# A change to a kernel

A Trainium2 kernel in raw Bass for eight cores. Each change is traced through the code before it is run; then its result is given, and at the end why.

## The inputs

The reference program's inputs, by name, type and shape, before any split over the cores:

~~~text
L0_attn_x: float32 [8, 512, 128]
L0_attn_Wq: float32 [128, 128]
L0_attn_bq: float32 [128]
L0_attn_Wk: float32 [128, 128]
L0_attn_bk: float32 [128]
L0_attn_Wv: float32 [128, 128]
L0_attn_bv: float32 [128]
L0_attn_Wo: float32 [128, 128]
L0_attn_bo: float32 [128]
L0_ffn_g1: float32 [128]
L0_ffn_be1: float32 [128]
L0_ffn_mix_w: float32 [128, 128]
L0_ffn_mix_b: float32 [128]
L0_ffn_g2: float32 [128]
L0_ffn_be2: float32 [128]
L0_ffn_router_w: float32 [128, 8]
L0_ffn_w1: float32 [8, 128, 512]
L0_ffn_b1: float32 [8, 512]
L0_ffn_w2: float32 [8, 512, 128]
L0_ffn_b2: float32 [8, 128]
L0_c: float32 [8, 128]
L0_wmod: float32 [128, 768]
L1_attn_phase: float32 [4, 128]
L1_attn_Wq: float32 [128, 512]
L1_attn_bq: float32 [512]
L1_attn_Wk: float32 [128, 512]
L1_attn_bk: float32 [512]
L1_attn_Wv: float32 [128, 512]
L1_attn_bv: float32 [512]
L1_attn_Wo: float32 [512, 128]
L1_attn_bo: float32 [128]
L1_ffn_Wqkv: float32 [6, 128, 3072]
L1_ffn_q_scale: float32 [6, 64]
L1_ffn_k_scale: float32 [6, 64]
L1_ffn_Wo: float32 [6, 1024, 128]
L1_ffn_ln_g: float32 [6, 128]
L1_ffn_ln_b: float32 [6, 128]
L1_ffn_W1: float32 [6, 128, 682]
L1_ffn_b1: float32 [6, 682]
L1_ffn_W2: float32 [6, 341, 128]
L1_ffn_b2: float32 [6, 128]
L1_c: float32 [8, 128]
L1_wmod: float32 [128, 768]
~~~

## The kernel

This version passes the check below. Parts that the changes do not touch are left out, as marked.

~~~python
from contextlib import ExitStack
import numpy as np
import concourse.bass as bass
from concourse import mybir
F32 = mybir.dt.float32
BF16 = mybir.dt.bfloat16
ACT = mybir.ActivationFunctionType
ALU = mybir.AluOpType
AX_X = mybir.AxisListType.X
CORES = 8
B, T, D = 1, 512, 128
P = 128
TT = T // P
# ... lines 14 to 16 left out
BANK = 512
# ... lines 18 to 89 left out
    def __init__(self, core, ctx, source, target, scale, shift, bank=None):
        self.S, self.source, self.target, self.scale, self.shift = core, source, target, scale, shift
        self.before = core.normed
# ... lines 93 to 129 left out
    nc, S = core.nc, core
    x_loaded, square_loaded, cond_loaded, weights_loaded, rest_loaded = (
        core.sem(n) for n in ("x_loaded", "square_loaded", "cond_loaded", "weights_loaded", "rest_loaded"))
    S.wmod_loaded = [core.sem(f"wmod{l}_loaded") for l in range(2)]
    turned, taken, silu_ready, mod_done, w_turned = (
        core.sem(n) for n in ("x_turned", "x_taken", "silu_ready", "mod_done", "w_turned"))
# ... lines 136 to 161 left out
                for i, n in enumerate(("L0_attn_bq", "L0_attn_bk")):
                    pool.dma_start(S.bq[:, i:i + 1], column(A[n])).then_inc(weights_loaded, 16)
            @block.tensor
            def _(pe):
                pe.wait_ge(square_loaded, 16)
                pe.wait_ge(x_loaded, 16)
                for c in range(TT):
                    tr = pe.transpose(px[:, c // 2, P * (c % 2):P * (c % 2) + P], xt[:, c, :], S.ident[:, :])
                    if c % 2:
                        tr.then_inc(turned, 1)
                for i in range(HALVES):
                    pe.wait_ge(taken, i + 1)
                    norm.center(pe, i)
                for i in range(HALVES):
                    norm.mean(pe, i)
                pe.wait_ge(silu_ready, 1)
                pe.wait_ge(S.wmod_loaded[0], 16)
                for j in range(2):
                    mm = modulation(core, pe, pm[:, j:j + 1], 0, j)
                mm.then_inc(mod_done, 1)
                pe.wait_ge(weights_loaded, 16 * NWEIGHTS)
                for i in range(4):
                    tr = pe.transpose(pw[:, 0, P * i:P * i + P], w4[:, i, :], S.ident[:, :])
                tr.then_inc(w_turned, 1)
                for i in range(2):
                    pe.matmul(pw[:, 1, P * i:P * i + P], w4[:, i, :], S.swap0[:, :], start=True, stop=True)
                pe.matmul(pw[:, 1, 2 * P:2 * P + 2], S.swap0[:, :], S.bq[:, 0:2], start=True, stop=True).then_inc(w_turned, 1)
            @block.scalar
            def _(act):
                act.dma_start(S.square[:, :, :].rearrange("p n m -> p (n m)"), C["square"]).then_inc(square_loaded, 16)
                act.preload_act_table_set("silu_and_others")
                act.wait_ge(cond_loaded, 32)
                act.activation(silu[:, :], cond[:, :], ACT.Silu).then_inc(silu_ready, 1)
                for i in range(HALVES):
                    norm.square(act, i)
                act.preload_act_table_set("natural_log_exp_and_others")
                act.wait_ge(S.constants_set, 2)
                for i in range(HALVES):
                    norm.rstd(act, i)
                act.wait_ge(w_turned, 1)
                act.activation(S.w0[:, 0:4, :].rearrange("p n m -> p (n m)"), pw[:, 0, :], ACT.Identity)
                act.wait_ge(rest_loaded, 16 * NREST)
            @block.vector
            def _(dve):
                dve.memset(S.eps[:, :], EPS).then_inc(S.constants_set, 1)
                dve.memset(S.half_range[:, :], float(0.5 * np.log(LN_RANGE))).then_inc(S.constants_set, 1)
                for i in range(HALVES):
                    dve.wait_ge(turned, i + 1)
                    dve.tensor_copy(half_of(S.xr)(i), px[:, i, 0:HT]).then_inc(taken, 1)
                dve.wait_ge(mod_done, 1)
                dve.tensor_copy(S.mod[:, 0, 0, :], pm[:, 0:1]).then_inc(S.mod_step, 1)
                dve.tensor_scalar(S.mod[:, 0, 1, :], pm[:, 1:2], 1.0, None, ALU.add).then_inc(S.mod_step, 1)
                dve.wait_ge(S.mod_step, 2)
                for i in range(HALVES):
                    norm.apply(dve, i)
                dve.wait_ge(w_turned, 2)
                dve.tensor_copy(S.w0[:, 4:6, :].rearrange("p n m -> p (n m)"), pw[:, 1, 0:2 * P])
                dve.tensor_copy(S.bq[:, 2:4], pw[:, 1, 2 * P:2 * P + 2])
def modulation(core, pe, out, l, j):
    return pe.matmul(out, core.wmod[:, l, P * j:P * j + P], core.silu[:, l:l + 1], start=True, stop=True)
def finish_modulation(core, dve):
    S, raw = core, core.mod_raw
    n = 2
    def ordered(ins):
        nonlocal n
        n += 1
        ins.then_inc(S.mod_step, 1)
        dve.wait_ge(S.mod_step, n)
    for l, j in ((0, 3), (1, 0), (1, 3)):
        dve.tensor_copy(S.mod[:, l, j, :], raw[:, l, j:j + 1])
    for l, j in ((0, 4), (1, 1), (1, 4)):
        dve.tensor_scalar(S.mod[:, l, j, :], raw[:, l, j:j + 1], 1.0, None, ALU.add)
    for j in (2, 5):
        sign, size = S.gate_sign[:, :], S.gate_size[:, :]
        ordered(dve.tensor_scalar(sign, raw[:, :, j], 0.0, 2.0, ALU.is_ge, ALU.mult))
        ordered(dve.tensor_scalar(sign, sign, 1.0, None, ALU.subtract))
        ordered(dve.scalar_tensor_tensor(out=size, in0=raw[:, :, j], scalar=-1.0, in1=raw[:, :, j], op0=ALU.mult, op1=ALU.max))
        ordered(dve.tensor_scalar(size, size, 0.25, None, ALU.max))
        ordered(dve.tensor_tensor(S.mod[:, :, j, 0], sign, size, ALU.mult))
def attention0(core, loads, load_mask):
# ... lines 242 to 248 stand in the diff
    GH = 4
    NG = H0 // GH
    GS = GH * TT
    NP = 3
    KR = NP * NP * HD0
    KM = KR + NP
    NPT = 3 * QB
    LAG = GS + 8
    RING, MAXB = 5, 3
    score_bank = [MAXB + n % (RING - MAXB) for n in range(NS - LAG)]
    score_bank += [n % RING for n in range(LAG)]
    HEADS = [slice(0, GH), slice(GH, H0)]
    LAYS = [1, NP]
    stacked = [[core.sem(f"a0_stacked_{'qk'[x]}{part}") for part in range(2)] for x in range(2)]
    with ExitStack() as ctx:
        ta, tb, qk, rest = (core.sb(ctx, "a0_" + n, [P, 2, T]) for n in ("ta", "tb", "qk", "rest"))
        pt = core.sb(ctx, "a0_pt", [P, NPT, T])
        scratch = [nc.dram_tensor("a0_scratch_q", (NP, HD0, H0, T), BF16, kind="Internal").ap().rearrange("i d h t -> d i h t"),
                   nc.dram_tensor("a0_scratch_k", (HD0, NP, H0, T), BF16, kind="Internal").ap()]
        parts = core.sb(ctx, "a0_parts", [P, 2, NP, T], BF16)
        ones = core.sb(ctx, "a0_ones", [NP, T], BF16)
        qs = core.sb(ctx, "a0_stacked", [P, 2, H0, T], BF16)
        vv = core.sb(ctx, "a0_v", [P, TT, H0, 32])
        mx = core.sb(ctx, "a0_max", [P, NG, TT, GH])
        low = core.sb(ctx, "a0_low", [P, 2, TT, GH], BF16)
        rem = core.sb(ctx, "a0_rem", [P, TT, GH])
        mparts = core.sb(ctx, "a0_maxparts", [P, TT, NP, GH])
        rc = core.sb(ctx, "a0_rsum", [P, TT, GH])
        gated_bias = core.sb(ctx, "a0_gated_bias", [P, 1])
        on = tb[:, 0, :].rearrange("p (c m) -> p c m", c=TT)
        of, os_, mb = ta[:, 0, :], qk, parts[0:NP * GH, 0, 0:2, :]
        ring = core.ps(ctx, "a0_ring", [P, RING, BANK])
        og = core.ps(ctx, "a0_og", [P, 2, BANK])
        t1 = core.ps(ctx, "a0_turned", [P, BANK])
        def spill(eng, x, spilled):
            for i, step in enumerate((2, 4, 5)):
                eng.wait_ge(sm["parts_step"], 5 * x + step)
                eng.dma_start(scratch[x][:, i].rearrange("d h t -> h d t"), parts[:, x, i, :]).then_inc(sm[spilled], 16)
            eng.wait_ge(sm[spilled], 16 * NP)
        def lay(eng, x, part):
            heads = HEADS[part]
            cols = slice(T * heads.start, T * heads.stop)
            to = qs[0:KR, x, heads, :].rearrange("p h t -> p (h t)")
            if x == 0:
                rows = scratch[x].rearrange("d i h t -> (i d) (h t)")[:, cols]
                eng.dma_start(to, rows.unsqueeze(1).broadcast_to([NP * HD0, NP, rows.shape[1]])).then_inc(stacked[x][part], 16)
            else:
                rows = scratch[x].rearrange("d i h t -> (d i) (h t)")[:, cols]
                for i in range(NP):
                    eng.dma_start(to[NP * HD0 * i:NP * HD0 * (i + 1), :], rows).then_inc(stacked[x][part], 16)
        with nc.Block() as block:
            def head_of(n):
# ... lines 301 to 306 stand in the diff
                pool.memset(vv[:, :, :, HD0:HD0 + 1].rearrange("p c h m -> p c (h m)"), 1.0).then_inc(sm["zeroed"], 1)
# ... lines 308 to 313 stand in the diff
                sp.wait_ge(stacked[1][0], 16 * LAYS[1])
                lay(sp, 0, 1)
                for g in range(NG):
                    sp.wait_ge(sm["rows_taken"], g + 1)
                    for i in range(NP):
                        sp.dma_start(qs[KR + i:KR + i + 1, 0, GH * g:GH * (g + 1), :],
                                     mb[GH * i:GH * (i + 1), g % 2, :]).then_inc(sm["rows_ready"], 16)
                loads(sp)
            @block.tensor
            def _(pe):
                def project(i):
                    pe.matmul(ring[:, i, :], S.w0[:, (0, 4, 1, 5)[i], :], S.h[:, 0, :], start=True,
                              stop=True).then_inc(sm["projected"], 1)
                def values():
                    for c in range(TT):
                        mm = pe.matmul(t1[:, P * c:P * c + P], S.h[:, 0, P * c:P * c + P], S.w0[:, 2, :], start=True, stop=True)
                    mm.then_inc(sm["v_done"], 1)
                def turn_maxima(g):
                    pe.wait_ge(sm["part_step"], 6 * (g + 1))
                    if g:
                        pe.wait_ge(sm["rows_taken"], g)
                    else:
                        pe.wait_ge(sm["v_ready"], 1)
                    if g >= 2:
                        pe.wait_ge(sm["onorm_step"], 2 * (g - 1))
                    for c in range(TT):
                        tr = pe.transpose(t1[0:NP * GH, P * c:P * c + P], mparts[:, c, :, :].rearrange("p i j -> p (i j)"),
                                          S.ident[:, :])
                    tr.then_inc(sm["maxt_done"], 1)
                def turn_out(g):
                    pe.wait_ge(sm["o_ready"], g + 1)
                    if g:
                        pe.wait_ge(sm["onorm_step"], 2 * g)
                    pe.wait_ge(sm["rows_taken"], min(g + 2, NG))
                    for c in range(TT):
                        tr = pe.transpose(t1[:, P * c:P * c + P], os_[:, g % 2, P * c:P * c + P], S.ident[:, :])
                    tr.then_inc(sm["ot_done"], 1)
                def turn_normed():
                    pe.wait_ge(sm["onorm_step"], 2 * NG)
                    pe.wait_ge(sm["rows_taken"], NG)
                    for c in range(TT):
                        tr = pe.transpose(t1[:, P * c:P * c + P], on[:, c, :], S.ident[:, :])
                    tr.then_inc(sm["of_done"], 1)
                def project_out():
                    pe.wait_ge(sm["of_ready"], 1)
                    pe.matmul(t1[:, :], S.w0[:, 3, :], of[:, :], start=True, stop=True).then_inc(sm["y_done"], 1)
                def largest(n):
                    if n % NS in (0, GS):
                        for x in range(2):
# ... lines 363 to 374 stand in the diff
                    if before:
# ... lines 376 to 382 stand in the diff
                    if q == 0:
                        pe.wait_ge(sm["v_ready"], 1)
                    if c == 0 and g == 1:
                        pe.wait_ge(sm["mod_taken"], 1)
                    if c == 0 and g >= 2:
                        pe.wait_ge(sm["o_ready"], g - 1)
                    for n in range(QB * q, QB * q + QB):
                        j = n % GH
                        pe.wait_ge(sm["exp_done"], n + 1)
                        pe.matmul(og[32 * j:32 * j + 32, g % 2, :], vv[:, c, GH * g + j, :], pt[:, n % NPT, :],
                                  start=(c == 0), stop=(c == TT - 1)).then_inc(sm["pv_done"], 1)
                for i in range(4):
                    project(i)
                values()
                for l in range(2):
                    pe.wait_ge(S.wmod_loaded[l], 16)
                    for j in range(2 if l == 0 else 0, 6):
                        mm = modulation(core, pe, og[:, 1, 6 * l + j:6 * l + j + 1], l, j)
                mm.then_inc(sm["mod_done"], 1)
                pe.wait_ge(sm["rope_step"], 4)
                for step in range(NS + LAG):
                    if step < NS:
                        largest(step)
                    n = step - LAG
                    if n >= 0:
                        scores(n)
                        if n % QB == QB - 1 and n > QB:
                            weighted(n // QB - 1)
                        if n % GS == 7 and n > GS:
                            turn_out(n // GS - 1)
                    if step >= GS and step % GS == 2 and step // GS <= NG:
                        turn_maxima(step // GS - 1)
                weighted(NS // QB - 1)
                turn_out(NG - 1)
                turn_normed()
                project_out()
            @block.scalar
            def _(act):
                def exp(n):
                    act.wait_ge(sm["st_done"], n + 1)
                    if n >= NPT:
                        act.wait_ge(sm["pv_done"], n - NPT + 1)
                    act.activation(pt[:, n % NPT, :], ring[:, score_bank[n], :], ACT.Exp, scale=float(HD0) ** -0.5).then_inc(sm["exp_done"], 1)
                def take_maxima(g):
                    act.wait_ge(sm["maxt_done"], g + 1)
                    if g >= 2:
                        act.wait_ge(sm["rows_ready"], (g - 1) * 16 * NP)
                    act.activation(mb[:, g % 2, :], t1[0:NP * GH, :], ACT.Identity).then_inc(sm["rows_taken"], 1)
                def copy_out(g):
                    act.wait_ge(sm["pv_done"], GS * (g + 1))
# ... lines 433 to 438 stand in the diff
                for step in range(GS, NS + LAG):
                    if step % GS == 2 and step // GS <= NG:
                        take_maxima(step // GS - 1)
                    n = step - LAG
                    if n >= 0:
                        exp(n)
                        if n % GS == 4 and n > GS:
                            copy_out(n // GS - 1)
                copy_out(NG - 1)
                act.wait_ge(sm["of_done"], 1)
                act.activation(of[:, :], t1[:, :], ACT.Identity).then_inc(sm["of_ready"], 1)
            @block.vector
            def _(dve):
                def rope(i):
                    table, to = ((S.cos0, ta), (S.sin0, tb))[i % 2]
                    at = 2 * (i % 2) + i // 2
                    dve.wait_ge(sm["projected"], i + 1)
                    dve.scalar_tensor_tensor(out=to[:, i // 2, :], in0=ring[:, i, :], scalar=S.bq[:, at:at + 1], in1=table[:, :],
                                             op0=ALU.add, op1=ALU.mult).then_inc(sm["rope_step"], 1)
                def split(x):
                    n = 5 * x
                    def ordered(ins):
                        nonlocal n
                        n += 1
                        ins.then_inc(sm["parts_step"], 1)
                        if n % 5:
                            dve.wait_ge(sm["parts_step"], n)
                    dve.wait_ge(sm["rope_step"], 2 * x + 2)
                    ordered(dve.tensor_tensor(qk[:, x, :], ta[:, x, :], tb[:, x, :], ALU.add))
                    ordered(dve.tensor_copy(parts[:, x, 0, :], qk[:, x, :]))
                    ordered(dve.tensor_tensor(rest[:, x, :], qk[:, x, :], parts[:, x, 0, :], ALU.subtract))
                    ordered(dve.tensor_copy(parts[:, x, 1, :], rest[:, x, :]))
                    ordered(dve.tensor_tensor(parts[:, x, 2, :], rest[:, x, :], parts[:, x, 1, :], ALU.subtract))
                def add_bias():
                    dve.wait_ge(sm["v_done"], 1)
                    dve.wait_ge(sm["zeroed"], 2)
                    dve.tensor_tensor(vv[:, :, :, 0:HD0], t1[:, :].rearrange("p (c h d) -> p c h d", c=TT, h=H0),
                                      S.bv0[:, :].rearrange("p (h d) -> p h d", h=H0).unsqueeze(1).broadcast_to([P, TT, H0, HD0]),
                                      ALU.add).then_inc(sm["v_ready"], 1)
                def maximum(n):
                    h, c = n // TT, n % TT
                    dve.wait_ge(sm["score_done"], n + 1)
                    dve.tensor_reduce(mx[:, h // GH, c, h % GH:h % GH + 1], ring[:, n % MAXB, :], AX_X, ALU.max,
                                      negate=True).then_inc(sm["max_ready"], 1)
                def split_maxima(g):
                    n = 6 * g
                    def ordered(ins):
                        nonlocal n
                        n += 1
                        ins.then_inc(sm["part_step"], 1)
                        if n % 6:
                            dve.wait_ge(sm["part_step"], n)
                    dve.wait_ge(sm["max_ready"], GS * (g + 1))
                    if g:
                        dve.wait_ge(sm["maxt_done"], g)
                    ordered(dve.tensor_copy(low[:, 0, :, :], mx[:, g, :, :]))
                    ordered(dve.tensor_copy(mparts[:, :, 0, :], low[:, 0, :, :]))
                    ordered(dve.tensor_tensor(rem[:, :, :], mx[:, g, :, :], mparts[:, :, 0, :], ALU.subtract))
                    ordered(dve.tensor_copy(low[:, 1, :, :], rem[:, :, :]))
                    ordered(dve.tensor_copy(mparts[:, :, 1, :], low[:, 1, :, :]))
                    ordered(dve.tensor_tensor(mparts[:, :, 2, :], rem[:, :, :], mparts[:, :, 1, :], ALU.subtract))
                def normalize(g):
                    t = t1[:, :].rearrange("p (c j m) -> p c j m", c=TT, j=GH)
                    o = on[:, :, GH * HD0 * g:GH * HD0 * (g + 1)].rearrange("p c (j d) -> p c j d", j=GH)
                    dve.wait_ge(sm["ot_done"], g + 1)
                    dve.reciprocal(rc[:, :, :], t[:, :, :, HD0]).then_inc(sm["onorm_step"], 1)
                    dve.wait_ge(sm["onorm_step"], 2 * g + 1)
                    dve.tensor_tensor(o, t[:, :, :, 0:HD0], rc[:, :, :].unsqueeze(3).broadcast_to([P, TT, GH, HD0]),
                                      ALU.mult).then_inc(sm["onorm_step"], 1)
                dve.memset(ones[:, :], 1.0).then_inc(sm["ones_set"], 1)
                rope(0)
                rope(1)
                split(0)
                rope(2)
                rope(3)
                split(1)
                add_bias()
                dve.wait_ge(sm["mod_done"], 1)
                dve.tensor_copy(S.mod_raw[:, :, :].rearrange("p l j -> p (l j)")[:, 2:12], og[:, 1, 2:12]).then_inc(sm["mod_taken"], 1)
                dve.wait_ge(sm["mod_taken"], 1)
# ... lines 519 to 531 left out
                dve.wait_ge(sm["y_done"], 1)
# ... lines 533 to 536 left out
    nc, S = core.nc, core
# ... lines 538 to 587 left out
def experts_stage(core, attention, later_loads, cast, rw, b1, b2, low, loaded, w1, w2):
    nc, S = core.nc, core
    FC = F0 // P
    sm = {n: core.sem("ex_" + n) for n in ("logits biases_taken step route_exp turned taken zeroed h_done h_ready y_done c_done "
                                           "c_ready y_ready acc_ready summed").split()}
    ROUTE = 19
    with ExitStack() as ctx:
# ... lines 595 to 607 left out
        py = core.ps(ctx, "ex_py", [P, 2, BANK])
# ... lines 609 to 612 left out
        with nc.Block() as block:
# ... lines 614 to 617 left out
            def _(pe):
# ... lines 619 to 637 left out
                def down(e):
# ... lines 639 to 644 left out
                    mm.then_inc(sm["y_done"], 1)
# ... lines 646 to 662 left out
            def _(act):
                def hidden(e):
                    if e >= 2:
                        act.wait_ge(sm["y_done"], e - 1)
# ... lines 667 to 690 left out
            def _(pool):
                pool.memset(parts[:, :, :], 0.0).then_inc(sm["zeroed"], 1)
# ... lines 693 to 699 left out
            def _(dve):
# ... lines 701 to 731 left out
                dve.wait_ge(sm["zeroed"], 1)
# ... lines 733 to 742 left out
                for e in range(E0):
                    if e < E0 - 1:
                        dve.wait_ge(sm["y_done"], e + 1)
# ... lines 746 to 748 left out
                    if e == E0 - 1:
# ... lines 750 to 752 left out
                        dve.wait_ge(sm["y_done"], E0)
# ... lines 754 to 760 left out
    nc, S = core.nc, core
# ... lines 762 to 769 left out
        S.experts_loaded, gains, cast = core.sem("experts_loaded"), core.sem("gains_loaded"), core.sem("pick_loaded")
# ... lines 771 to 792 left out
class Attention1:
    def __init__(self, core, ctx):
        self.core = core
# ... lines 796 to 848 left out
    def run(self):
        nc, S, me = self.core.nc, self.core, self
        bqk, trig, tbias = self.bqk, self.trig, self.tbias
        sem = {n: S.sem("a1_" + n) for n in (
            "bias_turned projected queries_ready keys_ready scored values_done values_ready maxima_ready centered "
            "exp_done totals_ready rtotals_ready weights_ready weights_turned turned_ready weighed output_ready out_done "
            "bias_gated stream_biased").split()}
# ... lines 856 to 860 left out
        with ExitStack() as ctx:
# ... lines 862 to 867 left out
            ring = S.ps(ctx, "a1_ring", [P, 4, BANK])
# ... lines 869 to 873 left out
            with nc.Block() as block:
# ... lines 875 to 885 left out
                def _(pe):
                    def project(h, k):
# ... lines 888 to 890 left out
                        pe.matmul(ring[:, 2 * k + h % 2, :], w[:, HD1 * h:HD1 * h + HD1], S.h[:, 0, :], start=True,
                                  stop=True).then_inc(sem["projected"], 1)
                    def values(g):
                        if g >= 2:
                            pe.wait_ge(sem["values_ready"], g - 1)
                        for i in range(GB):
                            t0 = TB * (GB * g + i)
                            for h in range(H1):
                                mm = pe.matmul(ring[TB * h:TB * h + TB, g % 2, P * i:P * i + P], S.h[:, 0, t0:t0 + TB],
# ... lines 900 to 917 left out
                    def turn(g):
# ... lines 919 to 921 left out
                        for i in range(GB):
                            tr = pe.transpose(ring[:, 2 + g % 2, P * i:P * i + P], pn[:, g % 2, i, :], S.ident[:, :])
# ... lines 924 to 966 left out
                def _(act):
                    def queries(h):
                        act.wait_ge(sem["projected"], 2 * h + 1)
                        for part in range(PARTS):
                            act.activation(qp[:, part, :, h, :], ring[:, h % 2, :].rearrange("p (n t) -> p n t", t=TB),
# ... lines 972 to 976 left out
                    def take_turned(g):
# ... lines 978 to 980 left out
                        act.activation(at[:, g % 2, :, :].rearrange("p n (j q) -> p n j q", j=H1),
                                       ring[:, 2 + g % 2, :].rearrange("p (n q j) -> p n j q", n=GB, j=H1), ACT.Identity).then_inc(sem["turned_ready"], 1)
# ... lines 983 to 995 left out
                def _(dve):
                    def keys(h):
                        dve.wait_ge(sem["projected"], 2 * h + 2)
                        for part in range(PARTS):
                            dve.tensor_scalar(kp[:, part, :, h, :], ring[:, 2 + h % 2, :].rearrange("p (n t) -> p n t", t=TB),
# ... lines 1001 to 1011 left out
                    def add_bias(g):
# ... lines 1013 to 1015 left out
                        dve.tensor_tensor(vs[:, g % 2, :, :], ring[:, g % 2, :].rearrange("p (n m) -> p n m", m=HD1),
# ... lines 1017 to 1067 left out
class LocalLayers:
    def __init__(self, core, ctx):
        self.core = core
# ... lines 1071 to 1121 left out
    def run(self, A, result):
        nc, S, me = self.core.nc, self.core, self
        sem = {n: S.sem("la_" + n) for n in (
            "zeroed weights_zeroed tables_ready projected squared raw_sums sums_ready ln_step norms_ready rotated rotated_last "
            "scaled turned scored maxima_ready centered exp_ready totals_ready rtotals_ready weights_ready "
            "weights_turned weighed out_done v_done ff_centered ff_squared ff_var ff_ln ff_rstd ff_scaled ff_normed "
            "ff_up ff_gelu ff_down floor_set stream_done out_turned out_taken out_stored").split()}
# ... lines 1129 to 1133 left out
        with ExitStack() as ctx:
# ... lines 1135 to 1168 left out
            with nc.Block() as block:
                @block.tensor
                def _(pe):
# ... lines 1172 to 1181 left out
                    def project(n, m, _):
                        to = wide_bank("project", n, m)
                        w = layer_of(n) % 2
                        if n == 0 and m == 0:
                            pe.wait_ge(sem["zeroed"], 1)
# ... lines 1187 to 1301 left out
                def _(sp):
# ... lines 1303 to 1321 left out
                    sp.wait_ge(sem["zeroed"], 2)
# ... lines 1323 to 1330 left out
                def _(pool):
# ... lines 1332 to 1373 left out
                    pool.memset(S.xb[HALF:P, 0:1], 0.0).then_inc(sem["zeroed"], 1)
                    pool.wait_ge(sem["zeroed"], 1)
# ... lines 1376 to 1382 left out
                    pool.memset(vn[:, 3, :], 0.0).then_inc(sem["zeroed"], 1)
# ... lines 1384 to 1386 left out
                def _(act):
# ... lines 1388 to 1401 left out
                    def take_q(n, g):
# ... lines 1403 to 1406 left out
                        if n == 0 and g == 0:
                            act.wait_ge(sem["zeroed"], 2)
# ... lines 1409 to 1596 left out
TILE_STEPS = ("project values turn score turn_weights weigh out lay rotate rotate_last scale normalize squares inverse_norms "
              "take_q take_k take_v exps take_weights take_weighed sums rope mask center totals add_x").split()
# ... lines 1599 to 1639 left out
        S = Core(nc, ctx)
        S.xr = S.sb(ctx, "xr", [P, B, T])
        S.xa = S.sb(ctx, "xa", [P, 2, T + 1])
        S.xb = S.sb(ctx, "xb", [P, T + 1])
        layers = LocalLayers(S, ctx)
        S.square = S.sb(ctx, "square", [P, 4, P])
        S.ident, S.mean, S.center, S.swap0 = (S.square[:, i, :] for i in range(4))
        S.identb = S.sb(ctx, "identb", [P, P], BF16)
        S.mod = S.sb(ctx, "mod", [P, 2, 6, B])
        S.mod_raw = S.sb(ctx, "mod_raw", [P, 2, 6])
        S.gate_sign, S.gate_size = S.sb(ctx, "gate_sign", [P, 2]), S.sb(ctx, "gate_size", [P, 2])
        S.eps = S.sb(ctx, "eps", [P, 1])
        S.half_range = S.sb(ctx, "half_range", [P, 1])
        front = ctx.enter_context(ExitStack())
        S.h = S.sb(front, "h", [P, B, T])
        attention = Attention1(S, front)
        l0 = ctx.enter_context(ExitStack())
        S.n = S.sb(l0, "normed", [P, B, T])
        S.rope0 = S.sb(l0, "rope0", [P, 2, T])
        S.cos0, S.sin0 = S.rope0[:, 0, :], S.rope0[:, 1, :]
        S.pick = S.sb(l0, "pick", [P, E0, P], BF16)
        S.bq = S.sb(l0, "bq", [P, 4])
        S.bo0 = S.sb(l0, "bo0", [P, 1])
        S.bv0 = S.sb(l0, "bv0", [P, P])
        S.w0 = S.sb(l0, "w0", [P, 6, P])
        S.silu, S.wmod = S.sb(l0, "cond_silu", [P, 2]), S.sb(l0, "wmod", [P, 2, 6 * P])
        S.normed = 0
        S.norm_sems = {n: S.sem("norm_" + n) for n in ("centered", "squared", "variance", "ln", "rstd", "scaled", "applied")}
        S.mod_step = S.sem("modulation_step")
        S.constants_set = S.sem("constants_set")
# ... lines 1670 to 1691 left out
        for core in range(CORES):
# ... lines 1693 to 1696 left out
        for core in range(CORES):
# ... lines 1698 to 1703 left out
~~~

## The check

Each version is built for the chip and then run in the instruction-level simulator with its race detector on. The run must end, and the outputs must be finite and agree with the reference within bounds. A version can fail by a data race, a semaphore race, a deadlock, NaN or inf, wrong values, a read of memory that it has not written, or a refusal by the build. The simulator fills memory that was never written with NaN and refuses most reads of bytes that still belong to an earlier tile. The race detector takes semaphore waits and drains, with what follows from them, as order. Queue order serves between TensorE's matmuls and transposes, except in the row-tile case below; on another engine it does not order a compute instruction's write after an earlier compute instruction's read, whatever the distance. It also counts as data races, when nothing orders them, two engines on one PSUM bank and 32-partition quadrant, reads included; two matmuls from different row tiles of one tiling mode into one bank and quadrant; and two Pool instructions in which different Q7 cores both read or both write the same 16 partitions, the cores being counted from each operand's start partition. A wait on an engine's compute instruction covers its earlier compute instructions. Most reads of SBUF or PSUM bytes last written under another tensor's name are refused, padding included.

## Change 1, to the kernel above

~~~diff
--- before.py
+++ after.py
@@ -242,7 +242,7 @@
     nc, S = core.nc, core
     names = ("projected rope_step rotated parts_step v_done v_ready spilled_q spilled_k score_done max_ready part_step "
              "mod_done mod_taken maxt_done rows_taken rows_ready gated st_done exp_done pv_done o_ready ot_done onorm_step of_done of_ready "
-             "y_done zeroed ones_set ones_ready").split()
+             "y_done zeroed ones_set ones_ready rows_cleared").split()
     sm = {n: core.sem("a0_" + n) for n in names}
     NS = H0 * TT
     QB = 4
@@ -301,6 +301,8 @@
                 return n // GS, n // GH % TT, n % GH
             @block.gpsimd
             def _(pool):
+                pool.memset(qs[P // 2:P, :, :, :].rearrange("p x h t -> p (x h t)"), 0.0).then_inc(sm["rows_cleared"], 1)
+                pool.wait_ge(sm["rows_cleared"], 1)
                 pool.memset(vv[:, :, :, :].rearrange("p c h m -> p (c h m)"), 0.0).then_inc(sm["zeroed"], 1)
                 pool.wait_ge(sm["zeroed"], 1)
                 load_mask(pool)
@@ -308,6 +310,7 @@
             @block.sync
             def _(sp):
                 sp.wait_ge(sm["ones_set"], 1)
+                sp.wait_ge(sm["rows_cleared"], 1)
                 sp.dma_start(qs[KR:KM, 1, :, :], ones[:, :].unsqueeze(1).broadcast_to([NP, H0, T])).then_inc(sm["ones_ready"], 16)
                 spill(sp, 0, "spilled_q")
                 lay(sp, 0, 0)
@@ -363,12 +366,12 @@
                             pe.wait_ge(stacked[x][n // GS], 16 * LAYS[x])
                     if n >= MAXB:
                         pe.wait_ge(sm["max_ready"], n - MAXB + 1)
-                    pe.matmul(ring[:, n % MAXB, :], qs[0:KR, 0, n // TT, P * (n % TT):P * (n % TT) + P],
-                              qs[0:KR, 1, n // TT, :], start=True, stop=True).then_inc(sm["score_done"], 1)
+                    if n == 0:
+                        pe.wait_ge(sm["ones_ready"], 16)
+                    pe.matmul(ring[:, n % MAXB, :], qs[:, 0, n // TT, P * (n % TT):P * (n % TT) + P],
+                              qs[:, 1, n // TT, :], start=True, stop=True).then_inc(sm["score_done"], 1)
                 def scores(n):
                     g, c, j = head_of(n)
-                    if n == 0:
-                        pe.wait_ge(sm["ones_ready"], 16)
                     if n % GS == 0:
                         pe.wait_ge(sm["rows_ready"], (g + 1) * 16 * NP)
                     before = [m for m in range(n) if score_bank[m] == score_bank[n]]
@@ -376,7 +379,7 @@
                         pe.wait_ge(sm["exp_done"], before[-1] + 1)
                     elif n >= NS - LAG:
                         pe.wait_ge(sm["max_ready"], NS)
-                    pe.matmul(ring[:, score_bank[n], :], qs[0:KM, 1, GH * g + j, P * c:P * c + P], qs[0:KM, 0, GH * g + j, :],
+                    pe.matmul(ring[:, score_bank[n], :], qs[:, 1, GH * g + j, P * c:P * c + P], qs[:, 0, GH * g + j, :],
                               start=True, stop=True).then_inc(sm["st_done"], 1)
                 def weighted(q):
                     g, c, _ = head_of(QB * q)
@@ -433,6 +436,7 @@
                     if g >= 2:
                         act.wait_ge(sm["ot_done"], g - 1)
                     act.activation(os_[:, g % 2, :], og[:, g % 2, :], ACT.Identity).then_inc(sm["o_ready"], 1)
+                act.wait_ge(sm["rows_cleared"], 1)
                 spill(act, 1, "spilled_k")
                 lay(act, 1, 0)
                 lay(act, 1, 1)
~~~

### Trace

1. The diff, hunk by hunk.
 - Names: one new semaphore, `rows_cleared`.
 - Pool: a memset of `qs[64:128]` (both x, all heads) to 0.0, then `rows_cleared` +1 and a Pool wait for 1.
 - SP: a wait for `rows_cleared` before the ones DMA.
 - `largest`: both operands grow from `qs[0:KR]` to all 128 rows, and the `ones_ready` wait at n == 0 moves here.
 - `scores`: that wait goes, and operands grow from `0:KM` to 128 rows.
 - ACT: a wait for `rows_cleared` before `spill(act, 1, ...)`.

2. Sizes. `t1` is viewed as (c h d) with 512 columns and TT = 4, so H0 * HD0 = 128. KR = 9 * HD0, and KM = KR + 3 must fit 128 partitions, so HD0 is at most 8. The H0 line is left out. HD0 = 8 gives H0 = 16, KR = 72, KM = 75, NG = 4, GS = 16, NS = 64, LAG = 24. HD0 = 4 would give KR = 36 and leave rows 39 to 63 uncovered. The printed lines do not exclude it, but a clear starting at 64 suits 72.

3. Is every row read by the wide matmuls written under the name `qs`? Rows 0 to 71 come from `lay` for x = 0 and x = 1. For x = 1, rows 72 to 74 come from the ones DMA. For x = 0, rows 72 to 74 hold the memset zero until the `mb` DMAs. Rows 75 to 127 hold zero on both sides. The memset starts at 64, so 64 to 127 has no gap above 71.

4. Can a `lay` DMA be overwritten by the memset on rows 64 to 71? SP issues `lay(sp, 0, 0)` and `lay(sp, 0, 1)` after its wait for `rows_cleared`. ACT issues both x = 1 lays after its own wait. The ones DMA and the `mb` DMAs are also behind SP's wait. Each writer follows the clear.

5. Does PE see the clear? At n = 0 `largest` waits `stacked[x][0]`, raised by DMAs issued after the clear, and then `ones_ready` >= 16. At n = 16 it waits `stacked[x][1]`. Both carry the memset's order into PE.

6. Does `largest` now add something? Rows 72 to 74 multiply q-side zeros by ones, giving 0. The rest gives 0 * 0. For this, head group g's `mb` rows must not land before its own `largest` steps. The DMA for g = 0 needs `rows_taken` 1, which follows `maxt_done` 1, `part_step` 6, and `split_maxima(0)` after `max_ready` >= 16. Those reductions follow `score_done` 16, so all 16 matmuls of heads 0 to 3 have finished. For g = 1 the count is 32 and for g = 3 it is 64. DMAs for g touch heads 4g to 4g+3 only, so `largest(17)`, head 4, shares no bytes with the g = 0 rows. That closes both the value question and the new read/write race.

7. `scores(0)` runs at step 24, after `largest(0)`, and waits `rows_ready` >= 48. PE passed `ones_ready` at step 0, so dropping the later wait loses nothing. `scores(16)` waits 96 and `scores(48)` waits 192, matching three DMAs of 16 per group. Zero rows 75 to 127 leave the sums unchanged.

8. Pool neighbours. The memset on partitions 64 to 127 is served by cores counted from its start, so cores 0 to 3 write partitions that cores 4 to 7 write in the next memset of `vv`. The GPSIMD engine reference says consecutive Pool instructions are no barrier between cores. `pool.wait_ge(sm["rows_cleared"], 1)` stands between them. The `zeroed` counts still reach 1, then 2.

9. Is a cycle possible? The Pool memset waits for nothing in this block. SP needs `ones_set`, DVE's first instruction, and `rows_cleared`. ACT needs `rows_cleared`. PE's moved `ones_ready` wait depends on SP's first DMA only. `rows_cleared` has one increment and every waiter asks for 1, so no other increment can satisfy it.

10. Legality. Memset of bf16 in SBUF on Pool, 64 partitions from 64, 2 * 16 * 512 = 16384 elements in one contiguous run. Matmuls have K = 128, M = 128, N = 512, one bank each, still at PE row 0. K of 72 or 75 already spanned beyond 64 rows, so no different row tile appears. PSUM banks and their waits are unaltered. No SBUF is added. One semaphore is added; the total against the 256 on the core, of which some are reserved, cannot be formed from the printed lines.

11. Forecast: no fault follows on the printed lines. The riskiest access is the `largest` read of q-side rows 72 to 74, which the `mb` DMAs later overwrite. It is closed by `dve.wait_ge(sm["max_ready"], GS * (g + 1))` and made finite by the ordered clear. The remaining doubt is the left-out H0 value.

Verdict before the run: it passes the check (chance of passing: 91 in 100).

### Result

The version passed the check.

## Why change 1 passed

A near version failed with a data race:

~~~text
RaceCondition: Serialization hazard (Pool instruction with Q7 core 0 writing SBUF partitions 64-79 then Pool instruction with Q7 core 4 writing SBUF partitions 64-79): the earlier instruction is Pool instruction #11 and engine Pool is only synchronized with Pool instructions through #10 when the current instruction issues; two Q7 cores both reading, or both writing, the same 16 SBUF partitions at the same time can corrupt data and hang the Pool engine (seen on trn2 hardware). Make the Pool engine wait for the earlier instruction's completion before it issues the current one.
Earlier instruction:
[cut]
~~~

From that version to this one:

~~~diff
--- before.py
+++ after.py
@@ -303,4 +303,5 @@
             def _(pool):
                 pool.memset(qs[P // 2:P, :, :, :].rearrange("p x h t -> p (x h t)"), 0.0).then_inc(sm["rows_cleared"], 1)
+                pool.wait_ge(sm["rows_cleared"], 1)
                 pool.memset(vv[:, :, :, :].rearrange("p c h m -> p (c h m)"), 0.0).then_inc(sm["zeroed"], 1)
                 pool.wait_ge(sm["zeroed"], 1)
~~~

The change adds a Pool instruction that starts at partition 64 directly ahead of one that starts at partition 0. In `pool.memset(qs[P // 2:P, :, :, :]...` the Q7 cores are counted from the operand's start, so core 0 writes partitions 64-79. In the following `pool.memset(vv[:, :, :, :]...` core 4 writes 64-79. The buffers differ; the shared partitions are the hazard. The GPSIMD skill page says that consecutive Pool instructions are no barrier between cores. The check and the message make two cores writing the same 16 partitions, with no wait between the two instructions, a fault.

`pool.wait_ge(sm["rows_cleared"], 1)` between the two memsets closes it. The near version lacks exactly that line. Its message names core 0 then core 4 on 64-79, with Pool synchronized only through #10 while #11 is the earlier instruction. The listing of the earlier instruction is cut, but core 0 writes 64-79 only when the operand starts at partition 64, as the `qs` memset's does, and the missing wait is the only line that differs.

The clear's other users are ordered too: SP and ACT each wait for `rows_cleared` before their first DMA into `qs`, and PE's first wide matmul waits for `stacked` and `ones_ready`. The `mb` rows reach a head group only after `dve.wait_ge(sm["max_ready"], GS * (g + 1))`, so `largest` multiplies zeros there.

On a chip. No chip run of this version is shown, and a pass in the simulator leaves that open.

The trace in hindsight. The forecast was right. Step 8 decided it: it placed cores 0 to 3 on partitions 64 to 127 in the first memset, cores 4 to 7 in the next, and quoted the wait between them. The message confirms that mapping for the first 16 of those partitions. Step 11 ranked the `largest` read of rows 72 to 74 as the riskiest access; the near version failed at the Pool pair instead. Steps 2, 3, 6 and 10 rested on a left-out head count: H0 = 16 and HD0 = 8 were inferred. The pass rules out, for the simulator, unwritten rows among those the matmuls read, and a refusal over the added semaphore. It prints neither H0 nor the semaphore total.

To carry over. When a Pool instruction starting at a nonzero partition is put beside another Pool instruction, count the Q7 cores from each start partition and check for a completion wait between them wherever different cores write the same 16 partitions, even in different buffers.
